# A change to a kernel

A Trainium2 kernel in raw Bass. Each change is traced through the code before it is run; then its result is given, and at the end why.

## The inputs

From the reference program:

~~~python
kernel_name = 'mk_lm_tower_d1_tok_ids1024_r4_288a64'
~~~

The reference program's inputs, by name, type and shape:

~~~text
x: int32 [4, 1024]
L0_tok_w1: float32 [64, 16]
L0_tok_b1: float32 [64]
L0_tok_w2: float32 [64, 64]
L0_tok_b2: float32 [64]
L0_tok_w3: float32 [64, 64]
L0_tok_b3: float32 [64]
L0_tok_wo: float32 [256, 64]
L0_tok_bo: float32 [256]
L0_tok_impulse_scale: float32 []
L0_attn_rms_mix_w: float32 [256]
L0_attn_rms_ffn_w: float32 [256]
L0_attn_Wg: float32 [256, 256]
L0_attn_bg: float32 [256]
L0_attn_Wv: float32 [256, 256]
L0_attn_bv: float32 [256]
L0_attn_Wd: float32 [256, 256]
L0_attn_bd: float32 [256]
L0_attn_W_gate: float32 [768, 256]
L0_attn_W_up: float32 [768, 256]
L0_attn_W_out: float32 [256, 768]
L0_ffn_w1: float32 [256, 1024]
L0_ffn_b1: float32 [1024]
L0_ffn_w2: float32 [1024, 256]
L0_ffn_b2: float32 [256]
~~~

## The kernel

This version passes the check below. Parts that the changes do not touch are left out, as marked.

~~~python
from contextlib import ExitStack
import concourse.bass as bass
from concourse import mybir
F32 = mybir.dt.float32
F32R = mybir.dt.float32r
I32 = mybir.dt.int32
I16 = mybir.dt.int16
ALU = mybir.AluOpType
ACT = mybir.ActivationFunctionType
P = 128
CH = 512
NT = CH // P
BITS = 16
HID = 64
D = 256
KD = D // P
TWO_PI = 6.283185
TURNS = 30.0 / 6.283185307179586
ROUND = 12582912.0
QUANT = 256.0
SEG = 64
LN_EPS, RMS_EPS = 1e-5, 1e-6
RA = 3
RG = 3
RM = 2
EARLY = 3
LATE = ((), (3,), (), (4,), (5,), ())
ACT_GRID = ((), (3,), (4,), (5,), (6,), (7,), ())
ACT_OPERAND = ((), (0,), (1, 2), (3,), (4,), (5,), ())
def tower(nc, ids, ids_rows, w_sine, w_emb, impulse, vectors, w_gvd, w_gu, w_out, f_w1, f_w2, f_b2,
          out):
    NTOK = ids.shape[0]
    NCH = NTOK // CH
    NPAIR = NCH // 2
    FS = w_out.shape[0] // P
    FF = f_w2.shape[0] // P
    NG = 3 * KD
    assert NCH % 2 == 0 and NCH >= 6
    REST = EARLY + sum(len(v) for v in LATE)
    with ExitStack() as ctx:
        def sb(name, shape, dt=F32):
            return ctx.enter_context(nc.sbuf_tensor(name, shape, dt))
        def sem(name):
            return ctx.enter_context(nc.semaphore(name))
# ... lines 45 to 47 left out
        for name, size in (("h", 1024), ("x", 1024), ("x2", 1024), ("xn", 1024), ("x3", 512),
                           ("h3", 2048), ("gvd", 3072), ("seg", 512), ("th", 1024),
                           ("mag", 2048), ("pos", 2048), ("grid", 3072)):
            place[name] = arena[:, used:used + size]
# ... lines 52 to 61 left out
        seg = place["seg"].bitcast(I16).rearrange("p (b n) -> p b n", b=RM)
        th = place["th"].rearrange("p (b n) -> p b n", b=2)
        mag = place["mag"].bitcast(I16).rearrange("p (b n) -> p b n", n=CH)
        pos = place["pos"].bitcast(I16).rearrange("p (b n) -> p b n", n=CH)
        grid = place["grid"].rearrange("p (b e n) -> p b e n", b=RG, e=2)
        st_gvd = place["gvd"][:, 0:1536]
        st_gu = place["grid"]
        st_out = arena[:, 9728:9728 + 1536]
        st_w1 = place["mag"]
        st_w2 = place["pos"]
# ... lines 72 to 80 left out
        sines3 = sb("sines3", [P, NPAIR, CH])
        xt = [sb(f"xt_{s}", [P, KD, CH], F32R) for s in ("a_hi", "a_lo", "b_hi", "b_lo")]
        xta, xtb = xt[0:2], xt[2:4]
        sw_hi = sb("sw_hi", [P, RA, CH], F32R)
        sw_lo = sb("sw_lo", [P, RA, CH], F32R)
        ffn = sb("ffn", [P, FF, CH], F32R)
        def pair(name, blocks, width):
            return [sb(f"{name}_{s}", [P, blocks, width], F32R) for s in ("hi", "lo")]
        wgvd, wgu, wout = pair("wgvd", KD, 3 * D), pair("wgu", KD, 2 * FS * P), pair("wout", FS, D)
# ... lines 90 to 92 left out
        ident = sb("ident", [P, P])
# ... lines 94 to 120 left out
        bank = [ctx.enter_context(nc.psum_tensor(f"bank{n}", [P, CH], F32)) for n in range(8)]
        mmb = bank[0:4]
        trb = bank[4:6]
        rowb = bank[6:8]
        loads = {n: sem(f"load_{n}") for n in ("ids", "tok", "small", "gvd", "gu", "out", "w1", "w2")}
        s_const = sem("const_ready")
        s_mask = sem("mask_ready")
        s_bits = sem("bits_ready")
# ... lines 129 to 139 left out
        K = {}
        def stage(name, per_chunk):
            s = sem(name)
            K[name] = per_chunk
            return (s, per_chunk)
        emb_mm, t1_mm, gvd_mm, t2_mm, t3_mm = (stage(n, k) for n, k in (
            ("emb_mm", 2), ("t1_mm", KD), ("gvd_mm", NG), ("t2_mm", 2), ("t3_mm", KD)))
        gu_mm, out_mm, t4_mm, f1_mm, f2_mm = (stage(n, k) for n, k in (
            ("gu_mm", 2 * FS), ("out_mm", FS), ("t4_mm", KD), ("f1_mm", FF), ("f2_mm", 2)))
        x3_rdy, h_rdy, t1_hi, gvd_th, sq_rdy, t3_hi = (stage(n, k) for n, k in (
            ("x3_rdy", 1), ("h_rdy", 1), ("t1_hi", KD), ("gvd_th", NG), ("sq_rdy", 1),
            ("t3_hi", KD)))
        th_rdy, sw_hi_rdy, t4_hi, mag_rdy, pos_rdy, grid_rdy = (stage(n, k) for n, k in (
            ("th_rdy", FS), ("sw_hi_rdy", FS), ("t4_hi", KD), ("mag_rdy", FF), ("pos_rdy", FF),
            ("grid_rdy", FF)))
        st_rdy, mv_rdy, xn_rdy, t1_lo, xs_rdy, scan_rdy = (stage(n, k) for n, k in (
            ("st_rdy", 1), ("mv_rdy", 1), ("xn_rdy", 1), ("t1_lo", KD), ("xs_rdy", KD),
            ("scan_rdy", KD)))
        x2_rdy, xn2_rdy, t3_lo, sg_rdy, sw_rdy = (stage(n, k) for n, k in (
            ("x2_rdy", 2), ("xn2_rdy", 1), ("t3_lo", KD), ("sg_rdy", FS), ("sw_rdy", FS)))
        h3_rdy, st3_rdy, mv3_rdy, xn3_rdy, t4_lo = (stage(n, k) for n, k in (
            ("h3_rdy", 2), ("st3_rdy", 1), ("mv3_rdy", 1), ("xn3_rdy", 1), ("t4_lo", KD)))
        seg_rdy, prod_rdy, interp_rdy, gelu_rdy, q_rdy, y_rdy = (stage(n, k) for n, k in (
            ("seg_rdy", FF), ("prod_rdy", FF), ("interp_rdy", FF), ("gelu_rdy", FF),
            ("q_rdy", 2), ("y_rdy", 2)))
        carry_rdy = stage("carry_rdy", 1)
        sw_lo_rdy = stage("sw_lo_rdy", FS)
        ln1_step, ln1_rdy, x_rdy, dec_rdy, r2_step, r2_rdy, hx_rdy = (stage(n, k) for n, k in (
            ("ln1_step", 1), ("ln1_rdy", 1), ("x_rdy", 1), ("dec_rdy", KD), ("r2_step", 1),
            ("r2_rdy", 1), ("hx_rdy", 1)))
        ln3_step, ln3_rdy, diff_rdy, ffn_rdy = (stage(n, k) for n, k in (
            ("ln3_step", 1), ("ln3_rdy", 1), ("diff_rdy", FF), ("ffn_rdy", FF)))
        stored = stage("stored", 16)
        def wait(eng, what, c, n, behind=0):
            s, per = what
            value = (c - behind) * per + n
            if isinstance(c, int):
                if value > 0:
                    eng.wait_ge(s, value)
            else:
                eng.wait_ge(s, value)
        def apart(eng):
            eng.nop(nofuse=True)
        GU0, GVD0, FF20, FF10 = 0, 2 * FS, 2 * FS + NG, 2 * FS + NG + 2
        USES = FF10 + FF
        assert USES % len(mmb) == 0
        def bank_free(eng, i, first, use):
            use, back = use - len(mmb), 0
            if use < 0:
                use, back = use + USES, 1
            j = i if isinstance(i, int) else first
            while True:
                if j - back < 0:
                    return
# ... lines 194 to 197 left out
                elif use < FF10:
                    offset = 2
                else:
                    offset = 1
                if 0 <= j - back - offset < NCH:
# ... lines 203 to 207 left out
            if use < GVD0:
                wait(eng, sw_rdy if use % 2 else sg_rdy, c, use // 2 + 1)
            elif use < FF20:
                wait(eng, gvd_th, c, use - GVD0 + 1)
# ... lines 212 to 215 left out
        def iterations(eng, body):
            body(0, 0, 0)
            body(1, 1, 0)
            with eng.Fori(0, NPAIR - 1) as r:
                body(2 * r + 2, 2, r + 1)
                body(2 * r + 3, 3, r + 1)
            body(NCH, NCH, NPAIR)
            body(NCH + 1, NCH + 1, NPAIR)
        def early(first):
            return FF if first == NCH else EARLY
        def active(first, looped_offset):
            return 0 <= first - looped_offset < NCH
        block = ctx.enter_context(nc.Block())
        @block.sync
        def _(sp):
            by_pair = ids.rearrange("(j g n) -> g j n", g=2, n=CH)
            for g in range(2):
                dst = bits_i[g * BITS:(g + 1) * BITS, :].rearrange("p (j n) -> p j n", n=CH)
                sp.dma_start(dst, by_pair[g].partition_broadcast(BITS)).then_inc(loads["ids"], 16)
            sp.dma_start(wt, w_sine).then_inc(loads["tok"], 16)
            sp.dma_start(vecs[:], vectors).then_inc(loads["tok"], 16)
            sp.dma_start(wemb[0:HID + 1, :], w_emb).then_inc(loads["small"], 16)
            sp.dma_start(ids_r, ids_rows).then_inc(loads["small"], 16)
            sp.dma_start(imp[:], impulse.partition_broadcast(P)).then_inc(loads["small"], 16)
            for name, dst, src in (("gvd", st_gvd, w_gvd), ("gu", st_gu, w_gu), ("out", st_out, w_out),
                                   ("w1", st_w1, f_w1), ("w2", st_w2, f_w2)):
                src = src.rearrange("(k p) n -> p k n", p=P)
                sp.dma_start(dst.rearrange("p (k n) -> p k n", k=src.shape[1]), src).then_inc(loads[name], 16)
            sp.dma_start(b2t[:], f_b2.partition_broadcast(P)).then_inc(stored[0], 16)
            o = out.rearrange("(c t p) d -> c p t d", t=NT, p=P)
            def body(i, first, pair_):
                if first == NCH + 1:
                    for half in range(2):
                        v = slice(2 * half, 2 * half + 2)
                        wait(sp, y_rdy, i - 2, half + 1)
                        sp.dma_start(o[i - 2][:, v], h3[:, first % 2, v]).then_inc(stored[0], 16)
                elif active(first, 2):
                    wait(sp, y_rdy, i - 2, 2)
                    sp.dma_start(o[i - 2], h3[:, first % 2]).then_inc(stored[0], 16)
            iterations(sp, body)
            sp.wait_ge(stored[0], 16 * (NCH + 2))
        NIDS, NTOKLOAD, NSMALL = 16 * 2, 16 * 2, 16 * 3
        @block.gpsimd
        def _(pool):
            nc.gpsimd.iota(shift[:], pattern=[[0, 1]], base=0, channel_multiplier=1).then_inc(s_const, 1)
            nc.gpsimd.memset(ones_i[:], 1).then_inc(s_const, 1)
            nc.gpsimd.memset(ident[:], 0.0).then_inc(s_const, 1)
            pool.wait_ge(s_const, 3)
            nc.gpsimd.affine_select(out=ident[:], in_=ident[:], compare_op=ALU.not_equal, fill=1.0, base=0,
                                    pattern=[[-1, P]], channel_multiplier=1).then_inc(s_const, 1)
            nc.gpsimd.memset(expo[:], -0.5).then_inc(s_const, 1)
            nc.gpsimd.memset(quarter[:], -0.25).then_inc(s_const, 1)
            pool.wait_ge(s_const, 6)
            nc.gpsimd.memset(x3[HID:HID + 1, :], 1.0).then_inc(s_const, 1)
            def decay(c, k):
                wait(pool, gvd_th, c, 3 * k + 3)
                apart(pool)
                nc.gpsimd.tensor_scalar(dec_t[:, k], dec_t[:, k], 0.499, 0.5, ALU.mult,
                                        ALU.add).then_inc(dec_rdy[0], 1)
            def difference(c, b):
                wait(pool, grid_rdy, c, b + 1)
                g = grid[:, b % RG]
                nc.gpsimd.tensor_tensor(g[:, 1], g[:, 1], g[:, 0], ALU.subtract).then_inc(diff_rdy[0], 1)
            def swiglu_lo(c, f):
                wait(pool, sw_hi_rdy, c, f + 1)
                nc.gpsimd.tensor_tensor(sw_lo[:, f % RA], th[:, f % 2], sw_hi[:, f % RA].bitcast(F32),
                                        ALU.subtract).then_inc(sw_lo_rdy[0], 1)
            def body(i, first, pair_):
                if active(first, 1):
                    swiglu_lo(i - 1, 0)
                if active(first, 1) and active(first, 2):
                    difference(i - 2, EARLY)
                if active(first, 0):
                    wait(pool, mv_rdy, i, 1)
                    apart(pool)
                    nc.gpsimd.tensor_scalar(nmean[:], mv[:, :, 0], -1.0, 0.0, ALU.mult, ALU.add)
                    nc.gpsimd.tensor_scalar(pin[:, 0:NT], mv[:, :, 1], 1.0, LN_EPS, ALU.mult, ALU.add)
                    nc.gpsimd.tensor_scalar(pin[:, NT:], mv[:, :, 1], 1.0 + RMS_EPS, RMS_EPS * LN_EPS, ALU.mult,
                                            ALU.add).then_inc(ln1_step[0], 1)
                    wait(pool, ln1_step, i, 1)
                    nc.gpsimd.tensor_tensor(scales[:], pin[:], expo[:, 0:2 * NT], ALU.pow).then_inc(ln1_rdy[0], 1)
                for f in range(1, FS):
                    if active(first, 1):
                        swiglu_lo(i - 1, f)
                    if active(first, 1) and active(first, 2) and EARLY + f < FF:
                        difference(i - 2, EARLY + f)
                    if f == FS - 1 and active(first, 0):
                        wait(pool, ln1_rdy, i, 1)
                        wait(pool, h_rdy, i, 1)
                        wait(pool, x2_rdy, i, 2, behind=1)
                        apart(pool)
                        for t in range(NT):
                            ins = nc.gpsimd.tensor_scalar(x[:, t], h[:, t], nmean[:, t:t + 1], scales[:, t:t + 1],
                                                          ALU.add, ALU.mult)
                        ins.then_inc(x_rdy[0], 1)
                if active(first, 0):
                    decay(i, 0)
                if active(first, 1):
# ... lines 314 to 329 left out
                    difference(i - 1, 1)
                if active(first, 0):
                    wait(pool, xn2_rdy, i, 1)
                    nc.gpsimd.tensor_tensor(place["x2"], place["x2"], place["h"], ALU.add).then_inc(hx_rdy[0], 1)
                if active(first, 1):
                    for b in range(2, early(first)):
                        difference(i - 1, b)
                if first == 0:
                    pool.wait_ge(s_whi, 5)
                    flat = lambda v: v[:].rearrange("p k n -> p (k n)")
                    nc.gpsimd.tensor_tensor(flat(wf2[1]), st_w2, flat(wf2[0]).bitcast(F32),
                                            ALU.subtract).then_inc(s_wlo_p, 1)
            iterations(pool, body)
        @block.tensor
        def _(pe):
            pe.wait_ge(loads["tok"], NTOKLOAD)
            for layer, w in enumerate((wt1, wt2, wt3)):
                for j in range(NPAIR):
                    if layer == 0:
                        pe.wait_ge(s_bits, j + 1)
                        src = bits_f[:, j]
                    else:
                        pe.wait_ge(s_tok_y, (layer - 1) * NPAIR + j + 1)
                        pe.wait_ge(s_tok_t, (layer - 1) * NPAIR + j + 1)
                        src = sines[:, j]
                    pe.matmul(mmb[j][:], w[:], src, start=True, stop=True).then_inc(s_tok_mm, 1)
            def embed(c):
                wait(pe, x3_rdy, c, 1)
                for t in range(NT):
                    mm = pe.matmul(rowb[t // 2][:, t % 2 * D:(t % 2 + 1) * D], x3[0:HID + 1, t * P:(t + 1) * P],
                                   wemb[0:HID + 1, :], start=True, stop=True)
                    if t % 2:
                        mm.then_inc(emb_mm[0], 1)
            def to_columns(src, done):
                for k in range(KD):
                    for t in range(NT):
                        mm = pe.transpose(trb[k][:, t * P:(t + 1) * P], src[:, t, k * P:(k + 1) * P], ident[:])
                    mm.then_inc(done[0], 1)
            def product(dst, w, cols, xs):
                terms = [(w[a][:, k, cols], xs[b][:, k]) for k in range(KD) for a, b in ((0, 0), (1, 0), (0, 1))]
                for n, (lhs, rhs) in enumerate(terms):
                    mm = pe.matmul(dst, lhs, rhs, start=n == 0, stop=n == len(terms) - 1)
                return mm
            def gate_up(i, first, f):
                for e in range(2):
                    use = GU0 + 2 * f + e
                    bank_free(pe, i, first, use)
                    n = e * FS + f
                    product(mmb[use % 4][:], wgu, slice(n * P, (n + 1) * P), xta).then_inc(gu_mm[0], 1)
            def swiglu_out(c, f):
                wait(pe, sw_hi_rdy, c, f + 1)
                wait(pe, sw_lo_rdy, c, f + 1)
                a = f % RA
                for t in range(NT):
                    dst = rowb[t // 2][:, t % 2 * D:(t % 2 + 1) * D]
                    rows_ = slice(t * P, (t + 1) * P)
                    for n, (lhs, rhs) in enumerate(((sw_hi, wout[0]), (sw_hi, wout[1]), (sw_lo, wout[0]))):
                        mm = pe.matmul(dst, lhs[:, a, rows_], rhs[:, f, :], start=f == 0 and n == 0 and t % 2 == 0,
                                       stop=f == FS - 1 and n == 2 and t % 2 == 1, skip_group_check=True)
                mm.then_inc(out_mm[0], 1)
            def down(i, first, t):
                use = FF20 + t // 2
                if t % 2 == 0:
                    bank_free(pe, i, first, use)
                for b in range(FF):
                    for e in range(2):
                        mm = pe.matmul(mmb[use % 4][:, t % 2 * D:(t % 2 + 1) * D], ffn[:, b, t * P:(t + 1) * P],
                                       wf2[e][:, b, :], start=b == 0 and e == 0, stop=b == FF - 1 and e == 1)
                if t % 2:
                    mm.then_inc(f2_mm[0], 1)
            def last_down(i):
                wait(pe, h3_rdy, i - 2, 2)
                for b in range(FF):
                    wait(pe, ffn_rdy, i - 2, b + 1)
                    for t in range(NT):
                        dst = rowb[t // 2][:, t % 2 * D:(t % 2 + 1) * D]
                        for e in range(2):
                            mm = pe.matmul(dst, ffn[:, b, t * P:(t + 1) * P], wf2[e][:, b, :],
                                           start=b == 0 and e == 0 and t % 2 == 0,
                                           stop=b == FF - 1 and e == 1 and t % 2 == 1, skip_group_check=True)
                        if b == FF - 1 and t % 2:
                            mm.then_inc(f2_mm[0], 1)
            def body(i, first, pair_):
                if active(first, 0):
                    if first == 0:
                        pe.wait_ge(loads["small"], NSMALL)
                        pe.wait_ge(s_const, 7)
                    wait(pe, h3_rdy, i - 1, 2, behind=1)
                    embed(i)
                if active(first, 1):
                    c = i - 1
                    wait(pe, t3_hi, c, KD)
                    wait(pe, t3_lo, c, KD)
                    if first == 1:
                        pe.wait_ge(s_whi, 2)
                        pe.wait_ge(s_wlo_v, 2 * KD)
                    for f in range(FS):
                        gate_up(i, first, f)
                        if f == 2:
                            if first == 1:
                                pe.wait_ge(s_wlo_v, 2 * KD + 1)
                            if active(first, 0):
                                wait(pe, h_rdy, i, 1)
                            else:
                                wait(pe, h3_rdy, c - 1, 2)
                        if f >= 2:
                            swiglu_out(c, f - 2)
                if active(first, 0):
                    wait(pe, xn_rdy, i, 1)
                    to_columns(xn, t1_mm)
                if active(first, 1):
                    swiglu_out(i - 1, FS - 2)
                    swiglu_out(i - 1, FS - 1)
                if active(first, 0):
                    if first == 0:
                        pe.wait_ge(s_whi, 1)
                        pe.wait_ge(s_wlo_v, KD)
                    wait(pe, t1_hi, i, KD)
                    wait(pe, t1_lo, i, KD)
                    for n in range(NG):
                        use = GVD0 + n
                        bank_free(pe, i, first, use)
                        col = (n % 3 * KD + n // 3) * P
                        product(mmb[use % 4][:], wgvd, slice(col, col + P), xta).then_inc(gvd_mm[0], 1)
                if first == NCH + 1:
                    last_down(i)
                elif active(first, 2):
                    wait(pe, ffn_rdy, i - 2, FF)
                    down(i, first, 0)
                    down(i, first, 1)
                    if first == NCH:
                        down(i, first, 2)
                if active(first, 1):
                    wait(pe, xn3_rdy, i - 1, 1)
                    to_columns(xn, t4_mm)
                if first == NCH:
                    down(i, first, 3)
                elif active(first, 2) and first < NCH:
                    down(i, first, 2)
                if active(first, 1):
                    wait(pe, t4_hi, i - 1, KD)
                    wait(pe, t4_lo, i - 1, KD)
                    if first == 1:
                        pe.wait_ge(s_wlo_v, 2 * KD + 2)
                        pe.wait_ge(s_wlo_p, 1)
                if active(first, 0):
                    wait(pe, scan_rdy, i, KD)
                    for half in range(2):
                        for t in (2 * half, 2 * half + 1):
                            for k in range(KD):
                                mm = pe.transpose(trb[half][:, (t % 2 * KD + k) * P:(t % 2 * KD + k + 1) * P],
                                                  gate_t[:, k, t * P:(t + 1) * P], ident[:])
                        mm.then_inc(t2_mm[0], 1)
                for b in range(FF):
                    if active(first, 1):
                        use = FF10 + b
                        bank_free(pe, i, first, use)
                        product(mmb[use % 4][:], wf1, slice(b * P, (b + 1) * P), xtb).then_inc(f1_mm[0], 1)
                    if b == 1 and active(first, 2) and first < NCH:
                        down(i, first, 3)
                    if b == FF - 2 and active(first, 0):
                        wait(pe, xn2_rdy, i, 1)
                        to_columns(xn, t3_mm)
            iterations(pe, body)
        @block.scalar
        def _(act):
            def scaled_hi(n, name, stg, w, k, scale):
                if k in (0, None):
                    act.wait_ge(loads[name], 16)
                if k is None:
                    ins = nc.scalar.activation(w[0][:].rearrange("p k n -> p (k n)"), stg, ACT.Copy, scale=scale)
                else:
                    ins = nc.scalar.activation(w[0][:, k], stg.rearrange("p (k n) -> p k n", k=KD)[:, k], ACT.Copy, scale=scale)
                if k in (KD - 1, None):
                    ins.then_inc(s_whi, 1)
            def take_sines(c, parity, pair_):
                wait(act, emb_mm, c, 2, behind=1)
                half = slice(parity * HID, (parity + 1) * HID)
                src = sines3[half, pair_] if isinstance(pair_, int) else sines3[half, bass.ds(pair_, 1), :].rearrange("p o n -> p (o n)")
                nc.scalar.activation(x3[0:HID, :], src, ACT.Copy).then_inc(x3_rdy[0], 1)
            def hi_parts(c, mm, dst, done):
                for k in range(KD):
                    wait(act, mm, c, k + 1)
                    nc.scalar.activation(dst[0][:, k], trb[k][:], ACT.Copy).then_inc(done[0], 1)
            def grid_values(c, b):
                wait(act, seg_rdy, c, b + 1)
                wait(act, gelu_rdy, c, b - RG + 1)
                g = grid[:, b % RG]
                nc.scalar.activation(g[:, 0], seg[:, b % RM], ACT.Gelu, scale=-1.0 / QUANT)
                nc.scalar.activation(g[:, 1], seg[:, b % RM], ACT.Gelu, scale=-1.0 / QUANT,
                                     bias=quarter[:]).then_inc(grid_rdy[0], 1)
            def to_operand(c, b):
                wait(act, gelu_rdy, c, b + 1)
                nc.scalar.activation(ffn[:, b], pos[:, b], ACT.Copy).then_inc(ffn_rdy[0], 1)
            def turns_of(n):
                layer, j = divmod(n, NPAIR)
                act.wait_ge(s_tok_mm, n + 1)
                nc.scalar.activation(turns[:, j], mmb[j][:], ACT.Identity, bias=bias_t[:, layer:layer + 1],
                                     scale=2 * TURNS if layer == 0 else TURNS).then_inc(s_tok_t, 1)
            def sine(n):
                layer, j = divmod(n, NPAIR)
                act.wait_ge(s_tok_r, n + 1)
                if layer == 1:
                    act.wait_ge(s_tok_mm, n + 1)
                dst = sines3[:, j] if layer == 2 else sines[:, j]
                nc.scalar.activation(dst, turns[:, j], ACT.Sin, scale=-TWO_PI).then_inc(s_tok_y, 1)
            act.wait_ge(s_const, 6)
            nc.scalar.activation(warm[:], quarter[:], ACT.Sin)
            act.wait_ge(s_bias, 1)
            for n in range(3 * NPAIR):
                turns_of(n)
                if n:
                    sine(n - 1)
                if n == 2 * NPAIR + 1:
                    act.wait_ge(s_tok_y, n)
                    take_sines(0, 0, 0)
            sine(3 * NPAIR - 1)
            act.wait_ge(s_vecs, 1)
            def body(i, first, pair_):
                parity = first % 2
                def take_embedding():
                    if first == 0:
                        act.wait_ge(s_act, 2)
                    wait(act, hx_rdy, i, 1, behind=1)
                    for t in range(NT):
                        if t % 2 == 0:
                            wait(act, emb_mm, i, t // 2 + 1)
                        if isinstance(i, int):
                            s = act_s[:, NT * i + t:NT * i + t + 1]
                        else:
                            s = act_s[:, bass.ds(NT * i + t, 1)]
                        ins = nc.scalar.activation(h[:, t], rowb[t // 2][:, t % 2 * D:(t % 2 + 1) * D], ACT.Copy, scale=s)
                    ins.then_inc(h_rdy[0], 1)
                if active(first, 1):
                    c = i - 1
                    if first == 1:
                        act.wait_ge(s_wlo_v, 2 * KD + 1)
                    for f in range(FS + 1):
                        if f < FS:
                            wait(act, gu_mm, c, 2 * f + 1)
                            wait(act, sw_lo_rdy, c, f - 1)
                            nc.scalar.activation(th[:, f % 2], mmb[(GU0 + 2 * f) % 4][:], ACT.Tanh,
                                                 scale=0.5).then_inc(th_rdy[0], 1)
                        if f == 0 and active(first, 0):
                            take_embedding()
                        if f >= 1:
                            wait(act, sw_rdy, c, f)
                            wait(act, out_mm, c, f - RA)
                            nc.scalar.activation(sw_hi[:, (f - 1) % RA], th[:, (f - 1) % 2], ACT.Copy).then_inc(sw_hi_rdy[0], 1)
                        if f == 2 and active(first, 0):
                            take_sines(i + 1, 1 - parity, pair_ if parity == 0 else (pair_ + 1) % NPAIR)
                        if active(first, 2):
                            for b in ACT_GRID[f]:
                                grid_values(i - 2, b)
                            for b in ACT_OPERAND[f]:
                                to_operand(i - 2, b)
                elif active(first, 0):
                    take_embedding()
                    for n, (name, stg, w) in enumerate((("gvd", st_gvd, wgvd), ("gu", st_gu, wgu))):
                        for k in range(KD):
                            scaled_hi(n, name, stg, w, k, norm_w[:, n, k:k + 1])
                    act.wait_ge(s_tok_y, 3 * NPAIR)
                    take_sines(i + 1, 1 - parity, pair_)
                if active(first, 0):
                    hi_parts(i, t1_mm, xta, t1_hi)
                if active(first, 1) and active(first, 2):
                    for b in range(REST, FF):
                        to_operand(i - 2, b)
                if active(first, 0):
                    wait(act, t2_mm, i, 2, behind=1)
                    for n in range(NG):
                        g, k = n % 3, n // 3
                        wait(act, gvd_mm, i, n + 1)
                        nc.scalar.activation(gvd[:, g, k], mmb[(GVD0 + n) % 4][:], ACT.Tanh, bias=gvd_b[:, g, k:k + 1],
                                             scale=1.0 if g == 1 else 0.5).then_inc(gvd_th[0], 1)
                if first == 0:
                    scaled_hi(2, "out", st_out, wout, None, 0.5)
                    scaled_hi(3, "w1", st_w1, wf1, None, QUANT)
                    scaled_hi(4, "w2", st_w2, wf2, None, 1.0)
                if first == 1:
                    act.wait_ge(s_wlo_v, 2 * KD + 2)
                    act.wait_ge(s_wlo_p, 1)
                if active(first, 1):
                    hi_parts(i - 1, t4_mm, xtb, t4_hi)
                for b in range(FF):
                    if active(first, 1):
                        c = i - 1
                        src = mmb[(FF10 + b) % 4][:]
                        wait(act, f1_mm, c, b + 1)
                        nc.scalar.activation(mag[:, b], src, ACT.Abs, bias=f1_b[:, b:b + 1]).then_inc(mag_rdy[0], 1)
                        nc.scalar.activation(pos[:, b], src, ACT.Relu, bias=f1_b[:, b:b + 1]).then_inc(pos_rdy[0], 1)
                    if b == 0 and active(first, 0):
                        wait(act, x2_rdy, i, 2)
                        for t in range(NT):
                            ins = nc.scalar.activation(trb[t // 2][:, t % 2 * D:(t % 2 + 1) * D], x2[:, t], ACT.Square,
                                                       accum_out=ss[:, t:t + 1])
                        ins.then_inc(sq_rdy[0], 1)
                    if active(first, 1) and 1 <= b <= early(first):
                        grid_values(i - 1, b - 1)
                    if first == NCH and b >= 4:
                        to_operand(i - 1, b - 4)
                    if b == 5 and active(first, 0):
                        hi_parts(i, t3_mm, xta, t3_hi)
                if first == NCH:
                    to_operand(i - 1, FF - 4)
                    grid_values(i - 1, FF - 1)
                    for b in range(FF - 3, FF):
                        to_operand(i - 1, b)
            iterations(act, body)
        @block.vector
        def _(dve):
            V = nc.vector
            dve.wait_ge(s_const, 2)
            V.tensor_scalar(shift[:], shift[:], BITS - 1, None, ALU.bitwise_and).then_inc(s_mask, 1)
            dve.wait_ge(s_mask, 1)
            V.tensor_tensor(bitmask[:], ones_i[:], shift[:], ALU.logical_shift_left).then_inc(s_mask, 1)
            dve.wait_ge(loads["ids"], NIDS)
            dve.wait_ge(s_mask, 2)
            for j in range(NPAIR):
# ... lines 649 to 651 left out
                dve.wait_ge(s_mask, 3 + j)
                V.tensor_scalar(bits_f[:, j], bits_i[:, cols], 0.0, 0.5, ALU.is_gt, ALU.subtract).then_inc(s_bits, 1)
                if j == 0:
                    dve.wait_ge(loads["tok"], NTOKLOAD)
                    V.tensor_scalar(bias_t, bias_t, TURNS, None, ALU.mult).then_inc(s_bias, 1)
            for n in range(3 * NPAIR):
                j = n % NPAIR
                dve.wait_ge(s_tok_t, n + 1)
                V.tensor_scalar(whole[:, j % 2], turns[:, j], ROUND, None, ALU.add).then_inc(s_tok_k, 1)
                dve.wait_ge(s_tok_k, n + 1)
                V.scalar_tensor_tensor(out=turns[:, j], in0=whole[:, j % 2], scalar=ROUND, in1=turns[:, j],
                                       op0=ALU.subtract, op1=ALU.subtract).then_inc(s_tok_r, 1)
                if n == NPAIR:
                    dve.wait_ge(loads["small"], NSMALL)
                    V.tensor_scalar(ids_r[:], ids_r[:], (1 << BITS) - 1, None, ALU.bitwise_and).then_inc(s_act, 1)
                    dve.wait_ge(s_act, 1)
                    V.tensor_scalar(act_s[:], ids_r[:], 1.0, imp[:, 0:1], ALU.min, ALU.mult).then_inc(s_act, 1)
                    V.tensor_scalar(gvd_b[:, 0], gvd_b[:, 0], 0.5, None, ALU.mult)
                    V.tensor_scalar(gvd_b[:, 2], gvd_b[:, 2], 0.5, None, ALU.mult)
                    V.tensor_scalar(f1_b[:], f1_b[:], QUANT, None, ALU.mult).then_inc(s_vecs, 1)
            def split_lo(n, stg, w, k):
                if k == 0:
                    dve.wait_ge(s_whi, n + 1)
                v = stg.rearrange("p (k n) -> p k n", k=KD)
                V.scalar_tensor_tensor(out=w[1][:, k], in0=v[:, k], scalar=norm_w[:, n, k:k + 1],
                                       in1=w[0][:, k].bitcast(F32), op0=ALU.mult, op1=ALU.subtract).then_inc(s_wlo_v, 1)
            def whole_lo(n, stg, w, scale):
                dve.wait_ge(s_whi, n + 1)
                flat = lambda v: v[:].rearrange("p k n -> p (k n)")
                V.scalar_tensor_tensor(out=flat(w[1]), in0=stg, scalar=scale, in1=flat(w[0]).bitcast(F32),
                                       op0=ALU.mult, op1=ALU.subtract).then_inc(s_wlo_v, 1)
            def lo_parts(c, hi_done, dst, done):
                for k in range(KD):
                    wait(dve, hi_done, c, k + 1)
                    V.tensor_tensor(dst[1][:, k], trb[k][:], dst[0][:, k].bitcast(F32), ALU.subtract).then_inc(done[0], 1)
            def segments(c, b):
                wait(dve, mag_rdy, c, b + 1)
                wait(dve, grid_rdy, c, b - RM + 1)
                V.tensor_scalar(seg[:, b % RM], mag[:, b], 32768 - SEG, None, ALU.bitwise_and)
                V.tensor_scalar(mag[:, b], mag[:, b], SEG - 1, None, ALU.bitwise_and).then_inc(seg_rdy[0], 1)
            def interpolate(c, b):
                g = grid[:, b % RG]
                wait(dve, diff_rdy, c, b + 1)
                wait(dve, seg_rdy, c, b + 1)
                V.tensor_tensor(g[:, 1], g[:, 1], mag[:, b], ALU.mult).then_inc(prod_rdy[0], 1)
                wait(dve, prod_rdy, c, b + 1)
                V.scalar_tensor_tensor(out=g[:, 0], in0=g[:, 1], scalar=1.0 / SEG, in1=g[:, 0], op0=ALU.mult,
                                       op1=ALU.add).then_inc(interp_rdy[0], 1)
                if b + 2 < FF:
                    segments(c, b + 2)
                wait(dve, interp_rdy, c, b + 1)
                wait(dve, pos_rdy, c, b + 1)
                V.scalar_tensor_tensor(out=pos[:, b], in0=g[:, 0], scalar=QUANT, in1=pos[:, b], op0=ALU.mult,
                                       op1=ALU.add).then_inc(gelu_rdy[0], 1)
            def final(c, parity, half, b):
                wait(dve, f2_mm, c, half + 1)
                V.tensor_tensor(b[:].bitcast(I32).rearrange("p (t d) -> p t d", t=2), b[:].rearrange("p (t d) -> p t d", t=2),
                                b2t[:].rearrange("p (o d) -> p o d", o=1).broadcast_to([P, 2, D]), ALU.add).then_inc(q_rdy[0], 1)
                res = h3[:, parity, 2 * half:2 * half + 2].rearrange("p t d -> p (t d)")
                wait(dve, q_rdy, c, half + 1)
                V.scalar_tensor_tensor(out=res, in0=b[:].bitcast(I32), scalar=1.0 / QUANT, in1=res, op0=ALU.mult,
                                       op1=ALU.add).then_inc(y_rdy[0], 1)
            def stats(src, st_, mv_, c, s_stage, m_stage):
                for t in range(NT):
                    ins = V.bn_stats(st_[:, t], src(t))
                ins.then_inc(s_stage[0], 1)
                wait(dve, s_stage, c, 1)
                apart(dve)
                for t in range(NT):
                    ins = V.bn_aggr(mv_[:, t], st_[:, t])
                ins.then_inc(m_stage[0], 1)
            def body(i, first, pair_):
                parity = first % 2
                down_bank = rowb if first == NCH + 1 else [mmb[(FF20 + half) % 4] for half in range(2)]
                def first_stats():
                    wait(dve, x_rdy, i, 1, behind=1)
                    wait(dve, h_rdy, i, 1)
                    stats(lambda t: h[:, t], st, mv, i, st_rdy, mv_rdy)
                def first_norm():
                    wait(dve, ln1_rdy, i, 1)
                    wait(dve, h_rdy, i, 1)
                    wait(dve, t3_mm, i, KD, behind=1)
                    for t in range(NT):
                        ins = V.tensor_scalar(xn[:, t], h[:, t], mv[:, t, 0:1], scales[:, NT + t:NT + t + 1],
                                              ALU.subtract, ALU.mult)
                    ins.then_inc(xn_rdy[0], 1)
                def third_norm(c):
                    wait(dve, ln3_rdy, c, 1)
                    if active(first, 0):
                        wait(dve, t1_mm, i, KD)
                    for t in range(NT):
                        ins = V.tensor_scalar(xn[:, t], h3[:, 1 - parity, t], mv3[:, t, 0:1], rstd3[:, t:t + 1],
                                              ALU.subtract, ALU.mult)
                    ins.then_inc(xn3_rdy[0], 1)
                if active(first, 1):
                    c = i - 1
                    for f in range(FS):
                        gate, up = mmb[(GU0 + 2 * f) % 4][:], mmb[(GU0 + 2 * f + 1) % 4][:]
                        wait(dve, th_rdy, c, f + 1)
                        V.scalar_tensor_tensor(out=th[:, f % 2], in0=th[:, f % 2], scalar=1.0, in1=gate, op0=ALU.add,
                                               op1=ALU.mult).then_inc(sg_rdy[0], 1)
                        wait(dve, gu_mm, c, 2 * f + 2)
                        wait(dve, sg_rdy, c, f + 1)
                        V.tensor_tensor(th[:, f % 2], th[:, f % 2], up, ALU.mult).then_inc(sw_rdy[0], 1)
                        if f == 0 and active(first, 0):
                            first_stats()
                        if active(first, 2):
                            for b in LATE[f]:
                                interpolate(i - 2, b)
                        if f == 2 and active(first, 0):
                            first_norm()
                    if active(first, 0):
                        lo_parts(i, t1_hi, xta, t1_lo)
                    if active(first, 2):
                        for b in range(REST, FF):
                            interpolate(i - 2, b)
                    wait(dve, stored, c, 0)
                    for half in range(2):
                        wait(dve, hx_rdy, c, 1)
                        wait(dve, out_mm, c, FS)
                        V.tensor_tensor(h3[:, 1 - parity, 2 * half:2 * half + 2].rearrange("p t d -> p (t d)"), rowb[half][:],
                                        x2[:, 2 * half:2 * half + 2].rearrange("p t d -> p (t d)"),
                                        ALU.add).then_inc(h3_rdy[0], 1)
                    wait(dve, h3_rdy, c, 2)
                    stats(lambda t: h3[:, 1 - parity, t], st3, mv3, c, st3_rdy, mv3_rdy)
                else:
                    if active(first, 0):
                        first_stats()
# ... lines 780 to 784 left out
                if active(first, 0):
                    for k in range(KD):
                        wait(dve, gvd_th, i, 3 * k + 2)
                        V.scalar_tensor_tensor(out=val_t[:, k], in0=gate_t[:, k], scalar=1.0, in1=val_t[:, k], op0=ALU.add,
                                               op1=ALU.mult).then_inc(xs_rdy[0], 1)
                        if first == 0 and k == 0:
                            split_lo(1, st_gu, wgu, 1)
                for k in range(KD):
                    if active(first, 0):
                        wait(dve, dec_rdy, i, k + 1)
                        wait(dve, xs_rdy, i, k + 1)
                        start = carry[:, k:k + 1] if parity else 0.0
                        V.tensor_tensor_scan(gate_t[:, k], dec_t[:, k], val_t[:, k], start, ALU.mult, ALU.add).then_inc(scan_rdy[0], 1)
                    if k == 0 and active(first, 1):
                        third_norm(i - 1)
                if first == 1:
                    dve.wait_ge(stored[0], 16)
                    V.tensor_scalar(b2t[:], b2t[:], QUANT, None, ALU.mult).then_inc(s_mask, 1)
                    dve.wait_ge(s_mask, NPAIR + 3)
                if active(first, 2):
                    final(i - 2, parity, 0, down_bank[0])
                if active(first, 0) and parity == 0:
                    wait(dve, scan_rdy, i, KD)
                    V.tensor_copy(carry[:], gate_t[:, :, CH - 1]).then_inc(carry_rdy[0], 1)
# ... lines 809 to 842 left out
def kernel(**inputs):
# ... lines 844 to 872 left out
    for name, v in laid:
        v = _np.ascontiguousarray(v)
        arrays[name] = v
        args.append(nc.dram_tensor(name, v.shape, _mybir.dt.from_np(v.dtype), kind="ExternalInput").ap())
    width = a[t + "wo"].shape[0]
    o = nc.dram_tensor("out", (batch * length, width), _mybir.dt.float32, kind="ExternalOutput").ap()
# ... lines 879 to 882 left out
~~~

## The check

Each version is built for the chip and then run in the instruction-level simulator with its race detector on. The run must end, and the outputs must be finite and agree with the reference within bounds. A version can fail by a data race, a semaphore race, a deadlock, NaN or inf, wrong values, a read of memory that it has not written, or a refusal by the build. The simulator fills memory that was never written with NaN and refuses most reads of bytes that still belong to an earlier tile.

## Change 1, to the kernel above

~~~diff
--- before.py
+++ after.py
@@ -23,6 +23,7 @@
 RA = 3
 RG = 3
 RM = 2
+WARM = (7, 9, 2, 2, 4)
 EARLY = 3
 LATE = ((), (3,), (), (4,), (5,), ())
 ACT_GRID = ((), (3,), (4,), (5,), (6,), (7,), ())
@@ -162,8 +163,9 @@
         seg_rdy, prod_rdy, interp_rdy, gelu_rdy, q_rdy, y_rdy = (stage(n, k) for n, k in (
             ("seg_rdy", FF), ("prod_rdy", FF), ("interp_rdy", FF), ("gelu_rdy", FF),
             ("q_rdy", 2), ("y_rdy", 2)))
+        sw_lo_last = stage("sw_lo_last", 1)
         carry_rdy = stage("carry_rdy", 1)
-        sw_lo_rdy = stage("sw_lo_rdy", FS)
+        sw_lo_rdy = stage("sw_lo_rdy", FS - 1)
         ln1_step, ln1_rdy, x_rdy, dec_rdy, r2_step, r2_rdy, hx_rdy = (stage(n, k) for n, k in (
             ("ln1_step", 1), ("ln1_rdy", 1), ("x_rdy", 1), ("dec_rdy", KD), ("r2_step", 1),
             ("r2_rdy", 1), ("hx_rdy", 1)))
@@ -295,7 +297,7 @@
                     wait(pool, ln1_step, i, 1)
                     nc.gpsimd.tensor_tensor(scales[:], pin[:], expo[:, 0:2 * NT], ALU.pow).then_inc(ln1_rdy[0], 1)
                 for f in range(1, FS):
-                    if active(first, 1):
+                    if active(first, 1) and f < FS - 1:
                         swiglu_lo(i - 1, f)
                     if active(first, 1) and active(first, 2) and EARLY + f < FF:
                         difference(i - 2, EARLY + f)
@@ -342,6 +344,12 @@
             iterations(pool, body)
         @block.tensor
         def _(pe):
+            def keep_warm(dst, n, moving=None):
+                moving = ident[:] if moving is None else moving
+                for _ in range(n):
+                    pe.matmul(dst[:, 0:moving.shape[1]], ident[:], moving, start=True, stop=True)
+            pe.wait_ge(s_const, 4)
+            keep_warm(trb[1], WARM[0])
             pe.wait_ge(loads["tok"], NTOKLOAD)
             for layer, w in enumerate((wt1, wt2, wt3)):
                 for j in range(NPAIR):
@@ -378,7 +386,10 @@
                     product(mmb[use % 4][:], wgu, slice(n * P, (n + 1) * P), xta).then_inc(gu_mm[0], 1)
             def swiglu_out(c, f):
                 wait(pe, sw_hi_rdy, c, f + 1)
-                wait(pe, sw_lo_rdy, c, f + 1)
+                if f < FS - 1:
+                    wait(pe, sw_lo_rdy, c, f + 1)
+                else:
+                    wait(pe, sw_lo_last, c, 1)
                 a = f % RA
                 for t in range(NT):
                     dst = rowb[t // 2][:, t % 2 * D:(t % 2 + 1) * D]
@@ -434,6 +445,8 @@
                                 wait(pe, h3_rdy, c - 1, 2)
                         if f >= 2:
                             swiglu_out(c, f - 2)
+                if first == 0:
+                    keep_warm(trb[1], WARM[1], sines3[:, 0])
                 if active(first, 0):
                     wait(pe, xn_rdy, i, 1)
                     to_columns(xn, t1_mm)
@@ -459,6 +472,9 @@
                     down(i, first, 1)
                     if first == NCH:
                         down(i, first, 2)
+                if first == 1:
+                    wait(pe, h3_rdy, i - 1, 2)
+                    keep_warm(rowb[1], WARM[2], sines3[:, 0])
                 if active(first, 1):
                     wait(pe, xn3_rdy, i - 1, 1)
                     to_columns(xn, t4_mm)
@@ -466,6 +482,8 @@
                     down(i, first, 3)
                 elif active(first, 2) and first < NCH:
                     down(i, first, 2)
+                if first == 1:
+                    keep_warm(rowb[1], WARM[3], sines3[:, 0])
                 if active(first, 1):
                     wait(pe, t4_hi, i - 1, KD)
                     wait(pe, t4_lo, i - 1, KD)
@@ -480,6 +498,8 @@
                                 mm = pe.transpose(trb[half][:, (t % 2 * KD + k) * P:(t % 2 * KD + k + 1) * P],
                                                   gate_t[:, k, t * P:(t + 1) * P], ident[:])
                         mm.then_inc(t2_mm[0], 1)
+                if first == 0:
+                    keep_warm(rowb[1], WARM[4], sines3[:, 0])
                 for b in range(FF):
                     if active(first, 1):
                         use = FF10 + b
@@ -567,7 +587,10 @@
                     for f in range(FS + 1):
                         if f < FS:
                             wait(act, gu_mm, c, 2 * f + 1)
-                            wait(act, sw_lo_rdy, c, f - 1)
+                            if f == 1:
+                                wait(act, sw_lo_last, c, 0)
+                            else:
+                                wait(act, sw_lo_rdy, c, max(f - 1, 0))
                             nc.scalar.activation(th[:, f % 2], mmb[(GU0 + 2 * f) % 4][:], ACT.Tanh,
                                                  scale=0.5).then_inc(th_rdy[0], 1)
                         if f == 0 and active(first, 0):
@@ -590,6 +613,7 @@
                             scaled_hi(n, name, stg, w, k, norm_w[:, n, k:k + 1])
                     act.wait_ge(s_tok_y, 3 * NPAIR)
                     take_sines(i + 1, 1 - parity, pair_)
+                    scaled_hi(2, "out", st_out, wout, None, 0.5)
                 if active(first, 0):
                     hi_parts(i, t1_mm, xta, t1_hi)
                 if active(first, 1) and active(first, 2):
@@ -603,7 +627,6 @@
                         nc.scalar.activation(gvd[:, g, k], mmb[(GVD0 + n) % 4][:], ACT.Tanh, bias=gvd_b[:, g, k:k + 1],
                                              scale=1.0 if g == 1 else 0.5).then_inc(gvd_th[0], 1)
                 if first == 0:
-                    scaled_hi(2, "out", st_out, wout, None, 0.5)
                     scaled_hi(3, "w1", st_w1, wf1, None, QUANT)
                     scaled_hi(4, "w2", st_w2, wf2, None, 1.0)
                 if first == 1:
@@ -760,6 +783,9 @@
                                 interpolate(i - 2, b)
                         if f == 2 and active(first, 0):
                             first_norm()
+                    wait(dve, sw_hi_rdy, c, FS)
+                    V.tensor_tensor(sw_lo[:, (FS - 1) % RA], th[:, (FS - 1) % 2], sw_hi[:, (FS - 1) % RA].bitcast(F32),
+                                    ALU.subtract).then_inc(sw_lo_last[0], 1)
                     if active(first, 0):
                         lo_parts(i, t1_hi, xta, t1_lo)
                     if active(first, 2):
~~~

### Trace

1. The hunks in order.
- `WARM = (7, 9, 2, 2, 4)`: counts of dummy matmuls.
- New stage `sw_lo_last` (1 per chunk); `sw_lo_rdy` drops to `FS - 1` per chunk.
- Pool skips `swiglu_lo` for f = FS-1.
- PE: `keep_warm`, `s_const >= 4`, 7 matmuls into `trb[1][:, 0:128]` (bank 5) from `ident`.
- `swiglu_out` waits on `sw_lo_last` for the last f.
- first == 0: 9 matmuls into `trb[1]`, moving `sines3[:, 0]`.
- first == 1: `h3_rdy` wait, 2 matmuls into `rowb[1]` (bank 7); later 2 more.
- first == 0: 4 matmuls into `rowb[1]` after the t2 transposes.
- ACT: new wait before the Tanh into `th[:, f % 2]`.
- `scaled_hi(2, "out", ...)` moves earlier on ACT (`wout[0]`, `st_out`, `s_whi`).
- DVE writes `sw_lo[:, (FS-1) % RA]`, increments `sw_lo_last`.

2. Sizes. `st_out` holds 1536 words = FS·D, so FS = 6; `LATE` has 6 entries and `ACT_GRID` 7, which agrees. FF = 2048/256 = 8. The last f is 5: `th` slot 1, `sw` slot 2. NPAIR is at most 4, since the preamble indexes `mmb[j]`.

3. `sw_lo_rdy` counts. Pool increments for f = 0..4, five per chunk. PE waits 5c + f + 1, at most 5c + 5. One engine increments it in order, so each value names one instruction. `sw_lo_last` gets one DVE increment per chunk, inside `if active(first, 1)`; PE waits c + 1. The counts agree.

4. ACT overwriting `th`. f = 0 writes slot 0, last read by pool for f = 4 of chunk c-1; the wait is 5c, exactly that increment. f = 1 writes slot 1, last read by the new DVE op of chunk c-1; `wait(act, sw_lo_last, c, 0)` gives c. For c = 1 that is 1, for c = 0 it is skipped. f = 2..5 wait 5c + f - 1, pool's op f-2 on the same slot. The `sw_hi` copy of f = 5 also reads slot 1; the DVE op waited `sw_hi_rdy` 6c + 6, so `sw_lo_last` covers it. Closed.

5. New DVE op. Inputs: `th[:, 1]` from DVE's `sw_rdy` op; ACT waited `sw_rdy` 6c + 6 before the copy that increments `sw_hi_rdy`, so the chain orders it. Output `sw_lo[:, 2]` was last read by `swiglu_out(c, 2)`. ACT at f = 6 runs `wait(act, out_mm, c, f - RA)` = 6c + 3, the completion of `swiglu_out(c, 2)`, before that copy. Output dtype F32R with an F32 bitcast input is a plain SBUF tensor_tensor with both inputs from partition 0. Next writer of slot 2 is pool at f = 2 of chunk c+1, behind `sw_hi_rdy` 6(c+1) + 3, whose copy (ACT f = 3) waited `out_mm` 6(c+1), so `swiglu_out(c, 5)` has finished.

6. Does the DVE wait deadlock? It needs ACT to pass f = 6: `sw_rdy` 6c + 6 (DVE, earlier), `out_mm` 6c + 3 (PE at f = 4, needing pool f = 2), and `ACT_OPERAND[5]` = `to_operand(i-2, 5)`, needing `gelu_rdy` from `LATE[4]`, earlier on DVE. `grid_values(i-2, 7)` needs `seg_rdy` 8, produced in `interpolate(5)`, and `gelu_rdy` 5; both precede the new op. PE reaches `swiglu_out(5)` after `to_columns(xn, t1_mm)`, which needs only `first_norm`. No cycle.

7. What pool loses. The removed op carried `wait(pool, sw_hi_rdy, c, 6)`. Its successor on pool is the `x` normalisation, with its own waits on `ln1_rdy`, `h_rdy`, `x2_rdy`; EARLY + 5 = 8 is not below FF, so no `difference` follows. `x` readers of the previous chunk are covered by `x2_rdy` behind 1.

8. First warm-up. `ident`: pool waits `s_const >= 3`, then `affine_select` gives 4, followed by the memsets of `expo` and `quarter` with no wait between. Can value 4 come from a later memset? The Trainium skill, GPSIMD Engine Reference, states each core runs the instructions in turn and an instruction completes only when all eight cores are done with it, so the select completes first. A detector could still object to a wait at 4 among unwaited increments; DVE's `s_const >= 2` has the same shape, but that alone does not decide it. Small residual risk. Bank 5 has no earlier user; operands are fp32 [128,128], output one bank.

9. WARM[1]: PE reads `sines3[:, 0]`, [128, 512] fp32. Writer: `sine(2·NPAIR)`, layer 2, j = 0, all partitions. PE before this point ran `embed(0)`, behind `x3_rdy` 1, from `take_sines(0, 0, 0)` at n = 2·NPAIR + 1. There ACT issues `sine(n - 1)`, then `act.wait_ge(s_tok_y, n)` = 2·NPAIR + 1 sines complete, including that one. Ordered. `sines3` is never rewritten. Bank 5 is next written by the t1 transposes; the Trainium skill, PSUM, states matmuls start and complete in program order. ACT reads only after `t1_mm`. Does another engine use `trb[1]` in the preamble? No printed line does.

10. WARM[4], first == 0, into `rowb[1]`. Last reader: `take_embedding` on ACT, last Copy increments `h_rdy`. PE waited `xn_rdy` 1, from `first_norm`, which waits `h_rdy`. The `first_norm` call for first == 0 lies in the left-out lines 780 to 784, but the function carries the wait. Next writer is `embed(1)` on PE with `start=True`, overwriting. Closed.

11. WARM[2] and [3], first == 1. `rowb[1]` holds the `swiglu_out(0)` sum, read by DVE's add into `h3`; `wait(pe, h3_rdy, 0, 2)` covers both halves. No group is open in bank 7: at first == 1 `down` is inactive and uses `mmb`. WARM[3] follows with no new reader in between. `embed(2)` overwrites both halves, and `swiglu_out` starts its group with `start` at t even, clearing the bank's bits. The `final` use of `rowb` occurs only at NCH + 1. These branches run only in the unrolled `body(0)` and `body(1)`; the loop passes first = 2, 3.

12. Moved `scaled_hi(2)`. `s_whi` order stays gvd, gu, out, w1, w2 = 1..5. It waits `loads["out"]` itself. `st_out` is arena 9728..11264. Layout: h 0, x 1024, x2 2048, xn 3072, x3 4096, h3 4608, gvd 6656..9728, seg 9728, th 10240..11264. So it aliases `seg` and `th`; ACT's first `th` write stays behind `s_wlo_v >= 2·KD + 1`, and reading earlier only widens the margin. `gvd` ends at 9728, no overlap. Its old place preceded `scaled_hi(3)`, which waits on its own load. The caller of `whole_lo(2)` is left out; the function waits `s_whi >= 3`. One semaphore is added.

13. Weighing. Every changed count agrees, and each new access has an ordering chain. The riskiest is the DVE write of `sw_lo[:, 2]`, closed by `wait(dve, sw_hi_rdy, c, FS)` through ACT's `out_mm` wait; next comes the `sines3[:, 0]` read, closed by `act.wait_ge(s_tok_y, n)` and `x3_rdy`. The `s_const >= 4` wait is the remaining doubt. The forecast is a pass.

Verdict before the run: it passes the check (chance of passing: 80 in 100).

### Result

The version passed the check.

## Why change 1 passed

A near version failed with a data race:

~~~text
PsumBankConflict: PSUM bank conflict (core 0): PE WRITE(bank7) and the earlier DVE READ(bank7) both use PSUM bank 7, partitions 0-31, and nothing orders them: the earlier instruction is DVE instruction #101 and engine PE is only synchronized with DVE instructions through #99.
Prior Instruction I-3263 : DVE TensorTensor wait:S[out_mm]>=6 out=[dt.float32@arena_set+5120:[[18432, 128], [1, 512]]] in=[dt.float32@bank7_set:[[512, 128], [1, 512]], dt.float32@arena_set+2560:[[18432, 128], [1, 512]]] op=AluOpType.add  update:S[h3_rdy]++1
[cut]
~~~

From that version to this one (the hunks that bear on the fault; 10 others are left out):

~~~diff
--- before.py
+++ after.py
@@ -470,4 +474,5 @@
                         down(i, first, 2)
                 if first == 1:
+                    wait(pe, h3_rdy, i - 1, 2)
                     keep_warm(rowb[1], WARM[2], sines3[:, 0])
                 if active(first, 1):
~~~

The weakest point is the dummy write `keep_warm(rowb[1], WARM[2], sines3[:, 0])` at `first == 1`. `rowb = bank[6:8]`, so `rowb[1]` is bank 7, which at that moment holds the `swiglu_out` sum of chunk 0. DVE reads it in the `V.tensor_tensor(h3[...], rowb[half][:], x2[...], ALU.add).then_inc(h3_rdy[0], 1)` loop, one increment per half.

The line that keeps it right is `wait(pe, h3_rdy, i - 1, 2)`. With i = 1 and 2 increments per chunk, the value is 0·2 + 2 = 2, the completion of the add for half 1.

The near version lacks that line. Its message names the prior instruction I-3263, a DVE TensorTensor add that waits `out_mm >= 6`, reads `bank7_set` and updates `h3_rdy`: the half 1 add of chunk 0. PE was synchronised with DVE only through #99, while the read is #101. The PE instruction is cut from the message; by the printed code it is the first `WARM[2]` matmul, the next PE write to bank 7 after the `swiglu_out` group of chunk 0 that `out_mm >= 6` closes. In the printed order the DVE instruction two places before the half 1 add is the last one of `lo_parts`, which PE waits for in `wait(pe, t1_lo, i, KD)`; that matches #99 against #101.

The rule comes from the message and from the Trainium skill, PSUM: two engines on one bank and quadrant at once raise a collision error, and the reader mostly gets wrong data. The dummy matmul also overwrites the sum being read. A run on the chip: not run.

The trace in hindsight. Step 11 decided it: it named bank 7, the DVE add into `h3` as its reader, and `wait(pe, h3_rdy, i - 1, 2)` as the closing line, the wait whose absence fails the near version. Steps 10 and 12 rested partly on left-out lines (the `first_norm` call at first == 0, the caller of `whole_lo`), and step 7 passed over the left-out part of the pool body. The pass settles step 8's doubt: the checker accepts `pe.wait_ge(s_const, 4)`. It settles nothing about the chip.

To carry over. When dummy warm-up matmuls are added into a PSUM bank that real work also uses, find the last VectorE or ScalarE reader or writer of that bank at that trip and check that TensorE is ordered after it: by a wait on its semaphore at the value covering it, or through a chain of waits, as in step 10.
